# A change to a kernel

A Trainium2 kernel in raw Bass. Each change is traced through the code before it is run; then its result is given, and at the end why.

## The kernel

This version passes the check below. Parts that the changes do not touch are left out, as marked.

~~~python
from contextlib import ExitStack
import numpy as np
import concourse.bass as bass
from concourse import mybir
F32 = mybir.dt.float32
BF16 = mybir.dt.bfloat16
ACT = mybir.ActivationFunctionType
ALU = mybir.AluOpType
AX = mybir.AxisListType
P = 128
SEQS, S, D = 64, 64, 128
STREAMS = 4
NB = 8
NT = NB // 2
TOK = NB * S
STRIP = 32
GROUPS = SEQS // (STREAMS * NB)
# ... lines 18 to 24 left out
KV_FROM = ["xf", "kf", "kf", "xf", "cf", "cf", "xf", "xf"]
ORDER = {
    "PE": """
        0.0.0 x qm pq qpair0 qpair1 Qpar pk Kpar Kpair qf pv first nz length lm maskrow lrow A0 mx0 mx1 A1 mx2 mx3 nm
        maxrow mrow; 0.0.1 x qm pq qpair0 qpair1 Qpar pk Kpar Kpair qf pv first nz length lm maskrow lrow; 0.0.2 x qm
        pq qpair0 qpair1 Qpar pk Kpar Kpair qf pv; 0.0.0 B0 e0 e1 B1 v0 v1; 0.1.0 O0; 0.0.0 e2 e3 v2 v3; 0.1.0 O1;
# ... lines 31 to 48 stand in the diff
        up3 silu3 down addff nq q pq qpair0 qpair1 Qpar pk Kpar Kpair pv A0 mx0 mx1 A1 mx2 mx3 nm maxrow mrow B0 e0 e1
        B1 v0 v1; 0.4.0 O0; 0.3.0 e2 e3 v2 v3; 0.4.0 O1; 0.3.1 o wo addwo ctx x up0 silu0 up1 silu1 up2 silu2 up3
# ... lines 51 to 134 left out
    "ACT": """
        0.0.0 x qm pq qpair0 qpair1 Qpar pk Kpar Kpair qf pv first nz length lm maskrow lrow A0 mx0 mx1 A1 mx2 mx3 nm
        maxrow mrow; 0.0.1 x qm pq qpair0 qpair1 Qpar pk Kpar Kpair qf pv first nz length lm maskrow lrow; 0.0.2 x qm
        pq qpair0 qpair1 Qpar pk Kpar Kpair qf pv; 0.0.0 B0 e0 e1 B1 v0 v1; 0.1.0 O0; 0.0.0 e2 e3 v2 v3; 0.1.0 O1;
# ... lines 139 to 156 stand in the diff
        up3 silu3 down addff nq q pq qpair0 qpair1 Qpar pk Kpar Kpair pv A0 mx0 mx1 A1 mx2 mx3 nm maxrow mrow B0 e0 e1
# ... lines 158 to 242 left out
    "DVE": """
        0.0.0 x qm pq qpair0 qpair1 Qpar pk Kpar Kpair qf pv first nz length lm maskrow lrow A0 mx0 mx1 A1 mx2 mx3 nm
        maxrow mrow; 0.0.1 x qm pq qpair0 qpair1 Qpar pk Kpar Kpair qf pv first nz length lm maskrow lrow; 0.0.2 x qm
        pq qpair0 qpair1 Qpar pk Kpar Kpair qf pv; 0.0.0 B0 e0 e1 B1 v0 v1; 0.1.0 O0; 0.0.0 e2 e3 v2 v3; 0.1.0 O1;
# ... lines 247 to 264 stand in the diff
        up3 silu3 down addff nq q pq qpair0 qpair1 Qpar pk Kpar Kpair pv A0 mx0 mx1 A1 mx2 mx3 nm maxrow mrow B0 e0 e1
# ... lines 266 to 350 left out
    "POOL": """
        0.0.0 x qm pq qpair0 qpair1 Qpar pk Kpar Kpair qf pv first nz length lm maskrow lrow A0 mx0 mx1 A1 mx2 mx3 nm
        maxrow mrow; 0.0.1 x qm pq qpair0 qpair1 Qpar pk Kpar Kpair qf pv first nz length lm maskrow lrow; 0.0.2 x qm
        pq qpair0 qpair1 Qpar pk Kpar Kpair qf pv; 0.0.0 B0 e0 e1 B1 v0 v1; 0.1.0 O0; 0.0.0 e2 e3 v2 v3; 0.1.0 O1;
# ... lines 355 to 372 stand in the diff
        up3 silu3 down addff nq q pq qpair0 qpair1 Qpar pk Kpar Kpair pv A0 mx0 mx1 A1 mx2 mx3 nm maxrow mrow B0 e0 e1
# ... lines 374 to 459 left out
WEIGHTS = (["wq0", "wk0", "wv0", "wq1", "wk1", "wv1", "fc1", "fc2", "wq2", "wk2", "wv2", "wo2"]
# ... lines 461 to 464 left out
COLUMNS = (["fc1_b", "q2_g", "q2_b", "kv2_g", "kv2_b"] + [f"u2_b{c}" for c in range(4)]
           + ["q3_g", "q3_b", "q4_g", "q4_b", "q5_g", "q5_b"] + [f"u4_b{c}" for c in range(4)]
           + ["bq5", "bq6", "bq7", "bk5", "bk6", "bk7"])
ROWS = ["n1_g", "n1_b", "n2_g", "n2_b", "n3_g", "n3_b", "fc2_b", "bo2", "d2_b", "d4_b",
        "e6_g", "e7_g", "e8_g", "e6_b", "e7_b", "e8_b", "bv5", "bv6", "bv7", "bff6", "bff7", "bff8"]
SPLIT = ROWS[-6:]
# ... lines 471 to 475 left out
def constants():
# ... lines 477 to 489 left out
    half = (p // 16 % 2)[:, None] == np.arange(2)
# ... lines 491 to 504 left out
        self.group = 0
class Signal:
    def __init__(self, ctx, nc, section, name):
        self.sem, self.name = ctx.enter_context(nc.semaphore(name)), name
        self.section, self.count = section, 0
        self.events = section.counts["signals"][name] = {}
    def mark(self, *event, by=1):
        self.count += by
        self.events[event + (self.section.group,)] = self.count
        return self.sem, by
    def at(self, *event, ago=0):
        if not self.section.known:
            return self.sem, 0
        return self.sem, self.section.known["signals"][self.name][event + (self.section.group - ago,)]
class Banks:
# ... lines 520 to 522 left out
        self.section, self.uses, self.last, self.turn = section, [0] * len(BANKS), {}, {}
# ... lines 524 to 527 left out
        if self.section.known and k in self.last:
# ... lines 529 to 538 left out
    def ready(self, *use, ago=0):
        if not self.section.known:
            return self.filled[0], 0
        k, n = self.section.known["filled"][use + (self.section.group - ago,)]
        return self.filled[k], n
    def drain(self, use, signal, *event):
        sem, by = signal.mark(*event)
# ... lines 546 to 552 left out
def network(nc, x, ctx_in, weights, columns, rows, const32, const16, out, known):
    x_g = x.rearrange("(i s j p) t d -> i s (p t) j d", i=GROUPS, s=STREAMS, p=2)
    c_g = ctx_in.rearrange("(i s j p) t d -> i s (p t) j d", i=GROUPS, s=STREAMS, p=2)
    o_g = out.rearrange("(i s j p) t d -> i s (p t) j d", i=GROUPS, s=STREAMS, p=2)
    with ExitStack() as ctx:
        def sb(name, shape, dt=F32):
            return ctx.enter_context(nc.sbuf_tensor(name, shape, dt))
        def per_stream(name, shape, dt=F32):
            return [sb(f"{name}{s}", shape, dt) for s in range(STREAMS)]
        W_all = sb("W_all", [P, len(WEIGHTS), 128])
        cols = sb("cols", [P, len(COLUMNS)])
        half = sb("half", [P, 4])
        bkpar = sb("bkpar", [P, 3, 2])
        bqside = sb("bqside", [P, 3, 2])
        row = sb("row", [P, len(ROWS) - len(SPLIT), 128])
        split = sb("split", [3, len(SPLIT), 128], BF16)
        c32 = sb("c32", [P, sum(w for _, w in CONST32)])
        c16 = sb("c16", [P, sum(w for _, w in CONST16)], BF16)
# ... lines 571 to 579 left out
        def col(name):
            i = COLUMNS.index(name)
            return cols[:, i:i + 1]
# ... lines 583 to 586 left out
        def K32(name):
            return pick(c32, CONST32, name)
        def K16(name):
            return pick(c16, CONST16, name)
        Xin = per_stream("Xin", [P, NT, 128])
        C = per_stream("C", [P, NT, 128])
# ... lines 593 to 597 left out
        kf = per_stream("kf", [P, TOK])
        cf = [c.rearrange("p j c -> p (j c)") for c in C]
        of = kf
        KQ = per_stream("KQ", [P, 4 * TOK])
        QK = per_stream("QK", [P, 4 * TOK], BF16)
        hid = [b.rearrange("p (c t) -> p c t", c=4) for b in KQ]
        tnh = [b[:].bitcast(F32).rearrange("p (c t) -> p c t", c=2) for b in QK]
        Kpar, Qpair = ([b[:, k:k + 2 * TOK].rearrange("p (b h t) -> p b h t", b=NB, h=2) for b in KQ]
                       for k in (0, 2 * TOK))
        Qpar, Kpair = ([b[:, k:k + 2 * TOK].rearrange("p (b h t) -> p b h t", b=NB, h=2) for b in QK]
                       for k in (0, 2 * TOK))
# ... lines 609 to 611 left out
        V8 = per_stream("V8", [P, NB, 8, 2, 9])
        V2 = per_stream("V2", [P, NB, 2, 2, 33])
        mx = per_stream("mx", [P, NB * 8])
        nm8 = per_stream("nm8", [P, 4 * NB, 2, 2], BF16)
        nm2 = per_stream("nm2", [P, NB, 2, 2], BF16)
        lm8 = per_stream("lm8", [P, 4 * NB, 2, 2], BF16)
        lm2 = per_stream("lm2", [P, NB, 2, 2], BF16)
        mrow = per_stream("mrow", [P, 512], BF16)
        lrow = per_stream("lrow", [P, 512], BF16)
        nz = per_stream("nz", [P, NB * 8], BF16)
# ... lines 622 to 627 left out
        mv = [sb(f"mv{i}", [P, NT, 2]) for i in range(2 * STREAMS)]
        rstd = [sb(f"rstd{i}", [P, NT]) for i in range(2 * STREAMS)]
        ve = [sb(f"ve{i}", [P, NT]) for i in range(2 * STREAMS)]
# ... lines 631 to 635 left out
        expo = sb("expo", [P, 3, NT])
        section = Section(known)
        banks = Banks(ctx, nc, section)
        signals = {}
        def sig(name):
# ... lines 641 to 650 stand in the diff
        operand = sig("operand")
        probs = sig("probs")
# ... lines 653 to 716 stand in the diff
            return 2 if PAIRS[a] == 8 else 1
        def exps(a):
            return 2 * halves(a) if PAIRS[a] == 8 else 1
        def exp_number(a, s, v):
            return (section.group * STREAMS * sum(exps(i) for i in ATTS) + STREAMS * sum(exps(i) for i in range(a))
                    + s * exps(a) + v)
        kv_of = lambda a, s: {"xf": xf, "kf": kf, "cf": cf}[KV_FROM[a]][s]
        def kv_event(a, s):
            if KV_FROM[a] == "cf":
                return "ctx", 3, s
            if KV_FROM[a] == "kf":
# ... lines 728 to 731 left out
        def walk(engine, step):
            for run in ORDER[engine].split(";"):
                where, *names = run.split()
                section.group, a, s = map(int, where.split("."))
                for name in names:
                    step(name, a, s)
# ... lines 738 to 755 stand in the diff
                        sp.dma_start(o_g[section.group, s], X[s][:]).then_inc(*x_out[s].mark(by=16))
                for s in range(STREAMS):
                    sp.wait_ge(*x_out[s].at())
                    sp.wait_ge(*x_in[s].at())
                    sp.wait_ge(*c_in[s].at())
            @block.tensor
            def _(pe):
                def turn(src, use):
                    t = banks.take(pe, RING_M, *use)
                    for j in range(NT):
                        mm = pe.transpose(t[:, 128 * j:128 * j + 128], src[:, j, :], K32("ident"))
# ... lines 767 to 772 left out
                    mm.then_inc(*banks.full(*use))
# ... lines 774 to 786 stand in the diff
                        else:
                            pe.wait_ge(*pool.at("enc", a, s))
                        turn(X[s] if a else Xin[s], use)
# ... lines 790 to 798 left out
                    elif name == "fc1":
                        pe.wait_ge(*operand.at("x1", a, s))
                        feature_major(xf[s], "fc1", use)
                    elif name == "fc2":
                        pe.wait_ge(*operand.at("fc1", a, s))
# ... lines 804 to 920 left out
                def scores(kind, a, s, half, stationary, moving):
# ... lines 922 to 938 left out
                    for k in range(len(banked)):
                        last[2 * k + 1].then_inc(*banks.full(kind, a, s, 2 * half + k))
                def values(a, s, v):
# ... lines 942 to 944 left out
                    half = v // 2 if pairs == 8 else v
# ... lines 946 to 952 left out
                    for u in range(2) if pairs == 8 else (half,):
                        for side in range(2):
                            h = 4 * (v % 2) + 2 * u + side if pairs == 8 else side
                            for b in range(4):
                                r = slice(64 * (b % 2), 64 * (b % 2) + 64)
                                at = w * (pairs * (b // 2) + h)
                                mm = pe.matmul(outputs[0][r, at:at + w], p[:, u, b, side, :],
                                               V[:, 4 * half + b, h].rearrange("p r d -> p (r d)"),
                                               start=True, stop=True)
                    if pairs == 2 or v % 2:
                        mm.then_inc(*banks.full("O", a, s, half))
                outputs = [None]
                walk("PE", step)
            @block.scalar
            def _(act):
                def move(dst, src, use, *event, f=ACT.Copy, **kw):
                    act.wait_ge(*banks.ready(*use))
# ... lines 970 to 975 stand in the diff
                    if name[0] == "e":
# ... lines 977 to 980 left out
                        act.wait_ge(*banks.ready("B", a, s, v))
# ... lines 982 to 1038 left out
                def exp_done(n):
                    per_group = STREAMS * sum(exps(i) for i in ATTS)
                    ago = section.group - n // per_group
# ... lines 1042 to 1045 left out
            def _(dve):
# ... lines 1047 to 1058 left out
                def norm_affine(name, *tag):
# ... lines 1060 to 1067 left out
                    for j in range(NT):
                        dve.scalar_tensor_tensor(out=X[s][:, j, :], in0=Y[s][:, j, :], scalar=rstd[lane(tag)][:, j:j + 1],
                                                 in1=rowb(name + "_b"), op0=ALU.mult, op1=ALU.add
                                                 ).then_inc(*vec.mark(*tag))
                def absent(sums, a, s):
                    dve.scalar_tensor_tensor(out=kz[s].rearrange("p (j r) -> p j r", r=2),
                                             in0=sums[:].unsqueeze(2).broadcast_to((P, NT, 2)), scalar=0.0,
                                             in1=K32("half").unsqueeze(1).broadcast_to((P, NT, 2)),
                                             op0=ALU.is_equal, op1=ALU.mult).then_inc(*vec.mark("kz", a, s))
                def present(a, s, op, absolute):
                    dve.tensor_reduce(am[s][:], (X if a else Xin)[s][:], AX.X, op, apply_absolute_value=absolute
                                      ).then_inc(*vec.mark("am", a, s))
                    dve.wait_ge(*vec.at("am", a, s))
                    dve.tensor_scalar(qm[s][:], am[s][:], 0.0, None, ALU.not_equal).then_inc(*vec.mark("qm", a, s))
                def outputs(a, s, half):
# ... lines 1083 to 1087 left out
                    if a == 0 and half == 0 and section.group:
                        dve.wait_ge(*pool.at("enc", 8, s, ago=1))
                    dve.wait_ge(*banks.ready(*use))
                    dve.reciprocal(rd[s][:, two, 0:heads], t[:, :, :, dh]).then_inc(*vec.mark("rd", a, s, half))
                    dve.wait_ge(*vec.at("rd", a, s, half))
                    f = rd
                    if QUERYMASK[a]:
                        dve.tensor_tensor(rq[s][:, two, 0:heads], rd[s][:, two, 0:heads],
                                          qm[s][:, two].unsqueeze(2).broadcast_to((P, 2, heads)), ALU.mult
                                          ).then_inc(*vec.mark("rq", a, s, half))
                        dve.wait_ge(*vec.at("rq", a, s, half))
                        f = rq
# ... lines 1100 to 1107 stand in the diff
                            dve.wait_ge(*x_in[s].at())
                            present(a, s, ALU.max, True)
                            dve.wait_ge(*vec.at("qm", a, s))
                            dve.tensor_copy(m0[s][:], qm[s][:]).then_inc(*vec.mark("m0", s))
                        else:
                            dve.wait_ge(*(vec.at("down", 5, s) if a == 5 else pool.at("enc", a, s)))
                            present(a, s, ALU.add, False)
# ... lines 1115 to 1118 left out
                    elif name == "sum":
                        dve.wait_ge(*vec.at("O", a - 1, s, 1))
                        if a == 1 and section.group:
                            dve.wait_ge(*x_out[s].at(ago=1))
                        dve.tensor_tensor(X[s][:], (Xin if a == 1 else X)[s][:], O[s][:], ALU.add).then_inc(*vec.mark("sum", a, s))
# ... lines 1124 to 1130 left out
                    elif name == "nkv" and a == 1:
                        dve.wait_ge(*vec.at("qm", a, s))
                        dve.wait_ge(*c_in[s].at())
                        for j in range(NT):
                            dve.tensor_scalar(Y2[s][:, j, :], C[s][:, j, :], qm[s][:, j:j + 1], None, ALU.mult
                                              ).then_inc(*vec.mark("kv", a, s))
                    elif name == "kvstats":
                        moments(C[s], "kv", a, s)
                        dve.tensor_reduce(ac[s][:], C[s][:], AX.X, ALU.add).then_inc(*vec.mark("ac", a, s))
# ... lines 1140 to 1225 left out
                    elif name == "nm":
                        pairs = PAIRS[a]
                        dve.wait_ge(*vec.at("mx", a, s))
                        for h in range(2):
                            dst = (nm8 if pairs == 8 else nm2)[s][r[h], :, h, :]
                            src = mx[s][r[h], 0:NB * pairs].rearrange("p (n h) -> p n h", h=2)
                            dve.tensor_scalar(dst, src, -1.0, None, ALU.mult).then_inc(*vec.mark("nm", a, s))
                    elif name in ("lrow", "mrow"):
                        dst, done, use = (lrow, "lrow", ("maskrow", a, s)) if name == "lrow" else (
                            mrow, "mrow", ("maxrow", a, s))
                        dve.wait_ge(*banks.ready(*use))
                        n = 2 * NB * PAIRS[a]
                        dve.tensor_tensor(dst[s][0:n, :].rearrange("p (m t) -> p m t", m=8),
                                          banks.of(*use)[0:n, 0:S].unsqueeze(1).broadcast_to((n, 8, S)),
                                          K32("own")[0:n, :].unsqueeze(2).broadcast_to(
                                              (n, 8, S)), ALU.mult).then_inc(*banks.drain(use, vec, done, a, s))
                        if name == "lrow":
                            dve.tensor_tensor(kms[s][0:n], banks.of(*use)[0:n, 0:S].unsqueeze(1).broadcast_to((n, 2, S)),
                                              K32("rows")[0:n, :].unsqueeze(2).broadcast_to((n, 2, S)), ALU.mult
                                              ).then_inc(*banks.drain(use, vec, "kms", a, s))
                    elif name[0:2] == "mx":
                        v = int(name[2])
                        dve.wait_ge(*banks.ready("A", a, s, v))
# ... lines 1249 to 1251 left out
                                          AX.X, ALU.max).then_inc(*banks.drain(("A", a, s, v), vec, "mx", a, s))
# ... lines 1253 to 1258 stand in the diff
                    if not sample:
                        g_.tensor_scalar(ve[i][:], mv[i][:, :, 1], 1e-5, None, ALU.add).then_inc(*pool.mark("ve", *tag))
                        g_.wait_ge(*pool.at("ve", *tag))
                        g_.tensor_tensor(rstd[i][:], ve[i][:], expo[:, 0, :], ALU.pow
                                         ).then_inc(*pool.mark("rstd", *tag))
                        return
                    g_.tensor_scalar(ve[i][:], mv[i][:, :, 1], D / (D - 1.0), None, ALU.mult
                                     ).then_inc(*pool.mark("ve", *tag))
                    g_.wait_ge(*pool.at("ve", *tag))
                    g_.tensor_tensor(dev[s][:], ve[i][:], expo[:, 1, :], ALU.pow).then_inc(*pool.mark("dev", *tag))
                    g_.wait_ge(*pool.at("dev", *tag))
                    g_.tensor_scalar(ve[i][:], dev[s][:], 1e-8, None, ALU.add).then_inc(*pool.mark("deve", *tag))
                    g_.wait_ge(*pool.at("deve", *tag))
                    g_.tensor_tensor(rstd[i][:], ve[i][:], expo[:, 2, :], ALU.pow).then_inc(*pool.mark("rstd", *tag))
                def add_bias(name, a, s):
                    g_.tensor_tensor(X[s][:], X[s][:], rowb({("wo", 3): "bo2", ("down", 3): "d2_b", ("down", 5): "d4_b"}[
                        name, a]).unsqueeze(1).broadcast_to((P, NT, 128)), ALU.add
                        ).then_inc(*pool.mark("bias", name, a, s))
                def step(name, a, s):
                    if name == "sum":
                        deviation(a >= 6, "x1", a, s)
                    elif name == "z":
                        deviation(False, "n3", a, s)
                    elif name == "kvstats":
                        deviation(False, "kv", a, s)
                    elif name == "n3" or (name == "addwo" and a > 3) or (name == "addff" and a == 3):
                        deviation(False, "q", a, s)
                    elif name == "wo" and a == 3:
                        g_.wait_ge(*vec.at("q", 2, s))
                        add_bias(name, a, s)
                    elif name == "down":
                        g_.wait_ge(*(banks.ready("x", 3, s) if a == 3 else vec.at("q", a, s)))
                        add_bias(name, a, s)
                    elif name == "leaky":
                        g_.wait_ge(*vec.at("leaky", a, s))
                        g_.tensor_tensor(X[s][:], X[s][:], Y[s][:], ALU.add).then_inc(*pool.mark("enc", a, s))
                walk("POOL", step)
# ... lines 1296 to 1316 left out
def kernel(**inputs):
# ... lines 1318 to 1327 left out
        args = [nc.dram_tensor(n, a.shape, BF16 if n == "const16" else F32, kind="ExternalInput").ap()
                for n, a in arrays.items()]
        out = nc.dram_tensor("out", (SEQS, S, D), F32, kind="ExternalOutput").ap()
        return nc, network(nc, *args, out, known)
    _, known = build(None)
    nc, _ = build(known)
    result = run_bass_kernel_spmd(nc, [arrays], core_ids=[0])
    return result.results[0]["out"]
~~~

## The check

Each version is built for the chip and then run in the instruction-level simulator with its race detector on. The run must end, and the outputs must be finite and agree with the reference within bounds. A version can fail by a data race, a semaphore race, a deadlock, NaN or inf, wrong values, a read of memory that it has not written, or a refusal by the build. The simulator fills memory that was never written with NaN and refuses most reads of bytes that still belong to an earlier tile. The race detector takes semaphore waits and drains, with what follows from them, as order. Queue order serves between TensorE's matmuls and transposes, except in the row-tile case below; on another engine it does not order a compute instruction's write after an earlier compute instruction's read, whatever the distance. It also counts as data races, when nothing orders them, two engines on one PSUM bank and 32-partition quadrant, reads included; two matmuls from different row tiles of one tiling mode into one bank and quadrant; and two Pool instructions in which different Q7 cores both read or both write the same 16 partitions, the cores being counted from each operand's start partition. A wait on an engine's compute instruction covers its earlier compute instructions. Most reads of SBUF or PSUM bytes last written under another tensor's name are refused, padding included.

## Change 1, to the kernel above

~~~diff
--- before.py
+++ after.py
@@ -31,18 +31,18 @@
         0.0.1 A0 mx0 mx1 A1 mx2 mx3 nm maxrow mrow B0 e0 e1 B1 v0 v1; 0.1.1 O0; 0.0.1 e2 e3 v2 v3; 0.1.1 O1; 0.0.2
         first nz length lm maskrow lrow A0 mx0 mx1 A1 mx2 mx3 nm maxrow mrow B0 e0 e1 B1 v0 v1; 0.1.2 O0; 0.0.2 e2 e3
         v2 v3; 0.1.2 O1; 0.0.3 x qm pq qpair0 qpair1 Qpar pk Kpar Kpair qf pv first nz length lm maskrow lrow A0 mx0
-        mx1 A1 mx2 mx3 nm maxrow mrow B0 e0 e1 B1 v0 v1; 0.1.3 O0; 0.0.3 e2 e3 v2 v3; 0.1.3 O1; 0.1.0 sum n1 x1 nkv kv
-        pk Kpar Kpair pq qpair0 qpair1 qf first Qpar nz pv length lm maskrow lrow A0 mx0 mx1 A1 mx2 mx3 nm maxrow mrow
-        B0 e0 e1 B1 v0 v1; 0.2.0 O0; 0.1.0 e2 e3 v2 v3; 0.2.0 O1; 0.1.1 sum n1 x1 nkv kv pk Kpar Kpair pq qpair0
-        qpair1 qf first Qpar nz pv length lm maskrow lrow A0 mx0 mx1 A1 mx2 mx3 nm maxrow mrow B0 e0 e1 B1 v0 v1;
-        0.2.1 O0; 0.1.1 e2 e3 v2 v3; 0.2.1 O1; 0.1.2 sum n1 x1 nkv kv pk Kpar Kpair pq qpair0 qpair1 qf first Qpar nz
-        pv length lm maskrow lrow A0 mx0 mx1 A1 mx2 mx3 nm maxrow mrow B0 e0 e1 B1 v0 v1; 0.2.2 O0; 0.1.2 e2 e3 v2 v3;
-        0.2.2 O1; 0.1.3 sum n1 x1 nkv kv pk Kpar Kpair pq qpair0 qpair1 qf first Qpar nz pv length lm maskrow lrow A0
-        mx0 mx1 A1 mx2 mx3 nm maxrow mrow B0 e0 e1 B1 v0 v1; 0.2.3 O0; 0.1.3 e2 e3 v2 v3; 0.2.3 O1; 0.2.0 kvstats sum
-        nkv kv n1 pk Kpar Kpair pv x1 fc1 fc2 z n3 nq q pq qpair0 qpair1 Qpar A0 mx0 mx1 A1 mx2 mx3 nm maxrow mrow B0
-        e0 e1 B1 v0 v1; 0.3.0 O0; 0.2.0 e2 e3 v2 v3; 0.3.0 O1; 0.2.1 kvstats sum nkv kv n1 pk Kpar Kpair pv x1 fc1 fc2
-        z n3 nq q pq qpair0 qpair1 Qpar A0 mx0 mx1 A1 mx2 mx3 nm maxrow mrow B0 e0 e1 B1 v0 v1; 0.3.1 O0; 0.2.1 e2 e3
-        v2 v3; 0.3.1 O1; 0.2.2 kvstats sum nkv kv n1 pk Kpar Kpair pv x1 fc1 fc2 z n3 nq q pq qpair0 qpair1 Qpar A0
+        mx1 A1 mx2 mx3 nm maxrow mrow B0 e0 e1 B1 v0 v1; 0.1.3 O0; 0.0.3 e2 e3 v2 v3; 0.1.3 O1; 0.1.0 split sum n1 x1
+        nkv kv pk Kpar Kpair pq qpair0 qpair1 qf first Qpar nz pv length lm maskrow lrow A0 mx0 mx1 A1 mx2 mx3 nm
+        maxrow mrow B0 e0 e1 B1 v0 v1; 0.2.0 O0; 0.1.0 e2 e3 v2 v3; 0.2.0 O1; 0.1.1 sum n1 x1 nkv kv pk Kpar Kpair pq
+        qpair0 qpair1 qf first Qpar nz pv length lm maskrow lrow A0 mx0 mx1 A1 mx2 mx3 nm maxrow mrow B0 e0 e1 B1 v0
+        v1; 0.2.1 O0; 0.1.1 e2 e3 v2 v3; 0.2.1 O1; 0.1.2 sum n1 x1 nkv kv pk Kpar Kpair pq qpair0 qpair1 qf first Qpar
+        nz pv length lm maskrow lrow A0 mx0 mx1 A1 mx2 mx3 nm maxrow mrow B0 e0 e1 B1 v0 v1; 0.2.2 O0; 0.1.2 e2 e3 v2
+        v3; 0.2.2 O1; 0.1.3 sum n1 x1 nkv kv pk Kpar Kpair pq qpair0 qpair1 qf first Qpar nz pv length lm maskrow lrow
+        A0 mx0 mx1 A1 mx2 mx3 nm maxrow mrow B0 e0 e1 B1 v0 v1; 0.2.3 O0; 0.1.3 e2 e3 v2 v3; 0.2.3 O1; 0.2.0 kvstats
+        sum nkv kv n1 pk Kpar Kpair pv x1 fc1 fc2 z n3 nq q pq qpair0 qpair1 Qpar A0 mx0 mx1 A1 mx2 mx3 nm maxrow mrow
+        B0 e0 e1 B1 v0 v1; 0.3.0 O0; 0.2.0 e2 e3 v2 v3; 0.3.0 O1; 0.2.1 kvstats sum nkv kv n1 pk Kpar Kpair pv x1 fc1
+        fc2 z n3 nq q pq qpair0 qpair1 Qpar A0 mx0 mx1 A1 mx2 mx3 nm maxrow mrow B0 e0 e1 B1 v0 v1; 0.3.1 O0; 0.2.1 e2
+        e3 v2 v3; 0.3.1 O1; 0.2.2 kvstats sum nkv kv n1 pk Kpar Kpair pv x1 fc1 fc2 z n3 nq q pq qpair0 qpair1 Qpar A0
         mx0 mx1 A1 mx2 mx3 nm maxrow mrow B0 e0 e1 B1 v0 v1; 0.3.2 O0; 0.2.2 e2 e3 v2 v3; 0.3.2 O1; 0.2.3 kvstats sum
         nkv kv n1 pk Kpar Kpair pv x1 fc1 fc2 z n3 nq q pq qpair0 qpair1 Qpar A0 mx0 mx1 A1 mx2 mx3 nm maxrow mrow B0
         e0 e1 B1 v0 v1; 0.3.3 O0; 0.2.3 e2 e3 v2 v3; 0.3.3 O1; 0.3.0 o wo addwo ctx x up0 silu0 up1 silu1 up2 silu2
@@ -139,18 +139,18 @@
         0.0.1 A0 mx0 mx1 A1 mx2 mx3 nm maxrow mrow B0 e0 e1 B1 v0 v1; 0.1.1 O0; 0.0.1 e2 e3 v2 v3; 0.1.1 O1; 0.0.2
         first nz length lm maskrow lrow A0 mx0 mx1 A1 mx2 mx3 nm maxrow mrow B0 e0 e1 B1 v0 v1; 0.1.2 O0; 0.0.2 e2 e3
         v2 v3; 0.1.2 O1; 0.0.3 x qm pq qpair0 qpair1 Qpar pk Kpar Kpair qf pv first nz length lm maskrow lrow A0 mx0
-        mx1 A1 mx2 mx3 nm maxrow mrow B0 e0 e1 B1 v0 v1; 0.1.3 O0; 0.0.3 e2 e3 v2 v3; 0.1.3 O1; 0.1.0 sum n1 x1 nkv kv
-        pk Kpar Kpair pq qpair0 qpair1 qf first Qpar nz pv length lm maskrow lrow A0 mx0 mx1 A1 mx2 mx3 nm maxrow mrow
-        B0 e0 e1 B1 v0 v1; 0.2.0 O0; 0.1.0 e2 e3 v2 v3; 0.2.0 O1; 0.1.1 sum n1 x1 nkv kv pk Kpar Kpair pq qpair0
-        qpair1 qf first Qpar nz pv length lm maskrow lrow A0 mx0 mx1 A1 mx2 mx3 nm maxrow mrow B0 e0 e1 B1 v0 v1;
-        0.2.1 O0; 0.1.1 e2 e3 v2 v3; 0.2.1 O1; 0.1.2 sum n1 x1 nkv kv pk Kpar Kpair pq qpair0 qpair1 qf first Qpar nz
-        pv length lm maskrow lrow A0 mx0 mx1 A1 mx2 mx3 nm maxrow mrow B0 e0 e1 B1 v0 v1; 0.2.2 O0; 0.1.2 e2 e3 v2 v3;
-        0.2.2 O1; 0.1.3 sum n1 x1 nkv kv pk Kpar Kpair pq qpair0 qpair1 qf first Qpar nz pv length lm maskrow lrow A0
-        mx0 mx1 A1 mx2 mx3 nm maxrow mrow B0 e0 e1 B1 v0 v1; 0.2.3 O0; 0.1.3 e2 e3 v2 v3; 0.2.3 O1; 0.2.0 kvstats sum
-        nkv kv n1 pk Kpar Kpair pv x1 fc1 fc2 z n3 nq q pq qpair0 qpair1 Qpar A0 mx0 mx1 A1 mx2 mx3 nm maxrow mrow B0
-        e0 e1 B1 v0 v1; 0.3.0 O0; 0.2.0 e2 e3 v2 v3; 0.3.0 O1; 0.2.1 kvstats sum nkv kv n1 pk Kpar Kpair pv x1 fc1 fc2
-        z n3 nq q pq qpair0 qpair1 Qpar A0 mx0 mx1 A1 mx2 mx3 nm maxrow mrow B0 e0 e1 B1 v0 v1; 0.3.1 O0; 0.2.1 e2 e3
-        v2 v3; 0.3.1 O1; 0.2.2 kvstats sum nkv kv n1 pk Kpar Kpair pv x1 fc1 fc2 z n3 nq q pq qpair0 qpair1 Qpar A0
+        mx1 A1 mx2 mx3 nm maxrow mrow B0 e0 e1 B1 v0 v1; 0.1.3 O0; 0.0.3 e2 e3 v2 v3; 0.1.3 O1; 0.1.0 split sum n1 x1
+        nkv kv pk Kpar Kpair pq qpair0 qpair1 qf first Qpar nz pv length lm maskrow lrow A0 mx0 mx1 A1 mx2 mx3 nm
+        maxrow mrow B0 e0 e1 B1 v0 v1; 0.2.0 O0; 0.1.0 e2 e3 v2 v3; 0.2.0 O1; 0.1.1 sum n1 x1 nkv kv pk Kpar Kpair pq
+        qpair0 qpair1 qf first Qpar nz pv length lm maskrow lrow A0 mx0 mx1 A1 mx2 mx3 nm maxrow mrow B0 e0 e1 B1 v0
+        v1; 0.2.1 O0; 0.1.1 e2 e3 v2 v3; 0.2.1 O1; 0.1.2 sum n1 x1 nkv kv pk Kpar Kpair pq qpair0 qpair1 qf first Qpar
+        nz pv length lm maskrow lrow A0 mx0 mx1 A1 mx2 mx3 nm maxrow mrow B0 e0 e1 B1 v0 v1; 0.2.2 O0; 0.1.2 e2 e3 v2
+        v3; 0.2.2 O1; 0.1.3 sum n1 x1 nkv kv pk Kpar Kpair pq qpair0 qpair1 qf first Qpar nz pv length lm maskrow lrow
+        A0 mx0 mx1 A1 mx2 mx3 nm maxrow mrow B0 e0 e1 B1 v0 v1; 0.2.3 O0; 0.1.3 e2 e3 v2 v3; 0.2.3 O1; 0.2.0 kvstats
+        sum nkv kv n1 pk Kpar Kpair pv x1 fc1 fc2 z n3 nq q pq qpair0 qpair1 Qpar A0 mx0 mx1 A1 mx2 mx3 nm maxrow mrow
+        B0 e0 e1 B1 v0 v1; 0.3.0 O0; 0.2.0 e2 e3 v2 v3; 0.3.0 O1; 0.2.1 kvstats sum nkv kv n1 pk Kpar Kpair pv x1 fc1
+        fc2 z n3 nq q pq qpair0 qpair1 Qpar A0 mx0 mx1 A1 mx2 mx3 nm maxrow mrow B0 e0 e1 B1 v0 v1; 0.3.1 O0; 0.2.1 e2
+        e3 v2 v3; 0.3.1 O1; 0.2.2 kvstats sum nkv kv n1 pk Kpar Kpair pv x1 fc1 fc2 z n3 nq q pq qpair0 qpair1 Qpar A0
         mx0 mx1 A1 mx2 mx3 nm maxrow mrow B0 e0 e1 B1 v0 v1; 0.3.2 O0; 0.2.2 e2 e3 v2 v3; 0.3.2 O1; 0.2.3 kvstats sum
         nkv kv n1 pk Kpar Kpair pv x1 fc1 fc2 z n3 nq q pq qpair0 qpair1 Qpar A0 mx0 mx1 A1 mx2 mx3 nm maxrow mrow B0
         e0 e1 B1 v0 v1; 0.3.3 O0; 0.2.3 e2 e3 v2 v3; 0.3.3 O1; 0.3.0 o wo addwo ctx x up0 silu0 up1 silu1 up2 silu2
@@ -247,18 +247,18 @@
         0.0.1 A0 mx0 mx1 A1 mx2 mx3 nm maxrow mrow B0 e0 e1 B1 v0 v1; 0.1.1 O0; 0.0.1 e2 e3 v2 v3; 0.1.1 O1; 0.0.2
         first nz length lm maskrow lrow A0 mx0 mx1 A1 mx2 mx3 nm maxrow mrow B0 e0 e1 B1 v0 v1; 0.1.2 O0; 0.0.2 e2 e3
         v2 v3; 0.1.2 O1; 0.0.3 x qm pq qpair0 qpair1 Qpar pk Kpar Kpair qf pv first nz length lm maskrow lrow A0 mx0
-        mx1 A1 mx2 mx3 nm maxrow mrow B0 e0 e1 B1 v0 v1; 0.1.3 O0; 0.0.3 e2 e3 v2 v3; 0.1.3 O1; 0.1.0 sum n1 x1 nkv kv
-        pk Kpar Kpair pq qpair0 qpair1 qf first Qpar nz pv length lm maskrow lrow A0 mx0 mx1 A1 mx2 mx3 nm maxrow mrow
-        B0 e0 e1 B1 v0 v1; 0.2.0 O0; 0.1.0 e2 e3 v2 v3; 0.2.0 O1; 0.1.1 sum n1 x1 nkv kv pk Kpar Kpair pq qpair0
-        qpair1 qf first Qpar nz pv length lm maskrow lrow A0 mx0 mx1 A1 mx2 mx3 nm maxrow mrow B0 e0 e1 B1 v0 v1;
-        0.2.1 O0; 0.1.1 e2 e3 v2 v3; 0.2.1 O1; 0.1.2 sum n1 x1 nkv kv pk Kpar Kpair pq qpair0 qpair1 qf first Qpar nz
-        pv length lm maskrow lrow A0 mx0 mx1 A1 mx2 mx3 nm maxrow mrow B0 e0 e1 B1 v0 v1; 0.2.2 O0; 0.1.2 e2 e3 v2 v3;
-        0.2.2 O1; 0.1.3 sum n1 x1 nkv kv pk Kpar Kpair pq qpair0 qpair1 qf first Qpar nz pv length lm maskrow lrow A0
-        mx0 mx1 A1 mx2 mx3 nm maxrow mrow B0 e0 e1 B1 v0 v1; 0.2.3 O0; 0.1.3 e2 e3 v2 v3; 0.2.3 O1; 0.2.0 kvstats sum
-        nkv kv n1 pk Kpar Kpair pv x1 fc1 fc2 z n3 nq q pq qpair0 qpair1 Qpar A0 mx0 mx1 A1 mx2 mx3 nm maxrow mrow B0
-        e0 e1 B1 v0 v1; 0.3.0 O0; 0.2.0 e2 e3 v2 v3; 0.3.0 O1; 0.2.1 kvstats sum nkv kv n1 pk Kpar Kpair pv x1 fc1 fc2
-        z n3 nq q pq qpair0 qpair1 Qpar A0 mx0 mx1 A1 mx2 mx3 nm maxrow mrow B0 e0 e1 B1 v0 v1; 0.3.1 O0; 0.2.1 e2 e3
-        v2 v3; 0.3.1 O1; 0.2.2 kvstats sum nkv kv n1 pk Kpar Kpair pv x1 fc1 fc2 z n3 nq q pq qpair0 qpair1 Qpar A0
+        mx1 A1 mx2 mx3 nm maxrow mrow B0 e0 e1 B1 v0 v1; 0.1.3 O0; 0.0.3 e2 e3 v2 v3; 0.1.3 O1; 0.1.0 split sum n1 x1
+        nkv kv pk Kpar Kpair pq qpair0 qpair1 qf first Qpar nz pv length lm maskrow lrow A0 mx0 mx1 A1 mx2 mx3 nm
+        maxrow mrow B0 e0 e1 B1 v0 v1; 0.2.0 O0; 0.1.0 e2 e3 v2 v3; 0.2.0 O1; 0.1.1 sum n1 x1 nkv kv pk Kpar Kpair pq
+        qpair0 qpair1 qf first Qpar nz pv length lm maskrow lrow A0 mx0 mx1 A1 mx2 mx3 nm maxrow mrow B0 e0 e1 B1 v0
+        v1; 0.2.1 O0; 0.1.1 e2 e3 v2 v3; 0.2.1 O1; 0.1.2 sum n1 x1 nkv kv pk Kpar Kpair pq qpair0 qpair1 qf first Qpar
+        nz pv length lm maskrow lrow A0 mx0 mx1 A1 mx2 mx3 nm maxrow mrow B0 e0 e1 B1 v0 v1; 0.2.2 O0; 0.1.2 e2 e3 v2
+        v3; 0.2.2 O1; 0.1.3 sum n1 x1 nkv kv pk Kpar Kpair pq qpair0 qpair1 qf first Qpar nz pv length lm maskrow lrow
+        A0 mx0 mx1 A1 mx2 mx3 nm maxrow mrow B0 e0 e1 B1 v0 v1; 0.2.3 O0; 0.1.3 e2 e3 v2 v3; 0.2.3 O1; 0.2.0 kvstats
+        sum nkv kv n1 pk Kpar Kpair pv x1 fc1 fc2 z n3 nq q pq qpair0 qpair1 Qpar A0 mx0 mx1 A1 mx2 mx3 nm maxrow mrow
+        B0 e0 e1 B1 v0 v1; 0.3.0 O0; 0.2.0 e2 e3 v2 v3; 0.3.0 O1; 0.2.1 kvstats sum nkv kv n1 pk Kpar Kpair pv x1 fc1
+        fc2 z n3 nq q pq qpair0 qpair1 Qpar A0 mx0 mx1 A1 mx2 mx3 nm maxrow mrow B0 e0 e1 B1 v0 v1; 0.3.1 O0; 0.2.1 e2
+        e3 v2 v3; 0.3.1 O1; 0.2.2 kvstats sum nkv kv n1 pk Kpar Kpair pv x1 fc1 fc2 z n3 nq q pq qpair0 qpair1 Qpar A0
         mx0 mx1 A1 mx2 mx3 nm maxrow mrow B0 e0 e1 B1 v0 v1; 0.3.2 O0; 0.2.2 e2 e3 v2 v3; 0.3.2 O1; 0.2.3 kvstats sum
         nkv kv n1 pk Kpar Kpair pv x1 fc1 fc2 z n3 nq q pq qpair0 qpair1 Qpar A0 mx0 mx1 A1 mx2 mx3 nm maxrow mrow B0
         e0 e1 B1 v0 v1; 0.3.3 O0; 0.2.3 e2 e3 v2 v3; 0.3.3 O1; 0.3.0 o wo addwo ctx x up0 silu0 up1 silu1 up2 silu2
@@ -355,18 +355,18 @@
         0.0.1 A0 mx0 mx1 A1 mx2 mx3 nm maxrow mrow B0 e0 e1 B1 v0 v1; 0.1.1 O0; 0.0.1 e2 e3 v2 v3; 0.1.1 O1; 0.0.2
         first nz length lm maskrow lrow A0 mx0 mx1 A1 mx2 mx3 nm maxrow mrow B0 e0 e1 B1 v0 v1; 0.1.2 O0; 0.0.2 e2 e3
         v2 v3; 0.1.2 O1; 0.0.3 x qm pq qpair0 qpair1 Qpar pk Kpar Kpair qf pv first nz length lm maskrow lrow A0 mx0
-        mx1 A1 mx2 mx3 nm maxrow mrow B0 e0 e1 B1 v0 v1; 0.1.3 O0; 0.0.3 e2 e3 v2 v3; 0.1.3 O1; 0.1.0 sum n1 x1 nkv kv
-        pk Kpar Kpair pq qpair0 qpair1 qf first Qpar nz pv length lm maskrow lrow A0 mx0 mx1 A1 mx2 mx3 nm maxrow mrow
-        B0 e0 e1 B1 v0 v1; 0.2.0 O0; 0.1.0 e2 e3 v2 v3; 0.2.0 O1; 0.1.1 sum n1 x1 nkv kv pk Kpar Kpair pq qpair0
-        qpair1 qf first Qpar nz pv length lm maskrow lrow A0 mx0 mx1 A1 mx2 mx3 nm maxrow mrow B0 e0 e1 B1 v0 v1;
-        0.2.1 O0; 0.1.1 e2 e3 v2 v3; 0.2.1 O1; 0.1.2 sum n1 x1 nkv kv pk Kpar Kpair pq qpair0 qpair1 qf first Qpar nz
-        pv length lm maskrow lrow A0 mx0 mx1 A1 mx2 mx3 nm maxrow mrow B0 e0 e1 B1 v0 v1; 0.2.2 O0; 0.1.2 e2 e3 v2 v3;
-        0.2.2 O1; 0.1.3 sum n1 x1 nkv kv pk Kpar Kpair pq qpair0 qpair1 qf first Qpar nz pv length lm maskrow lrow A0
-        mx0 mx1 A1 mx2 mx3 nm maxrow mrow B0 e0 e1 B1 v0 v1; 0.2.3 O0; 0.1.3 e2 e3 v2 v3; 0.2.3 O1; 0.2.0 kvstats sum
-        nkv kv n1 pk Kpar Kpair pv x1 fc1 fc2 z n3 nq q pq qpair0 qpair1 Qpar A0 mx0 mx1 A1 mx2 mx3 nm maxrow mrow B0
-        e0 e1 B1 v0 v1; 0.3.0 O0; 0.2.0 e2 e3 v2 v3; 0.3.0 O1; 0.2.1 kvstats sum nkv kv n1 pk Kpar Kpair pv x1 fc1 fc2
-        z n3 nq q pq qpair0 qpair1 Qpar A0 mx0 mx1 A1 mx2 mx3 nm maxrow mrow B0 e0 e1 B1 v0 v1; 0.3.1 O0; 0.2.1 e2 e3
-        v2 v3; 0.3.1 O1; 0.2.2 kvstats sum nkv kv n1 pk Kpar Kpair pv x1 fc1 fc2 z n3 nq q pq qpair0 qpair1 Qpar A0
+        mx1 A1 mx2 mx3 nm maxrow mrow B0 e0 e1 B1 v0 v1; 0.1.3 O0; 0.0.3 e2 e3 v2 v3; 0.1.3 O1; 0.1.0 split sum n1 x1
+        nkv kv pk Kpar Kpair pq qpair0 qpair1 qf first Qpar nz pv length lm maskrow lrow A0 mx0 mx1 A1 mx2 mx3 nm
+        maxrow mrow B0 e0 e1 B1 v0 v1; 0.2.0 O0; 0.1.0 e2 e3 v2 v3; 0.2.0 O1; 0.1.1 sum n1 x1 nkv kv pk Kpar Kpair pq
+        qpair0 qpair1 qf first Qpar nz pv length lm maskrow lrow A0 mx0 mx1 A1 mx2 mx3 nm maxrow mrow B0 e0 e1 B1 v0
+        v1; 0.2.1 O0; 0.1.1 e2 e3 v2 v3; 0.2.1 O1; 0.1.2 sum n1 x1 nkv kv pk Kpar Kpair pq qpair0 qpair1 qf first Qpar
+        nz pv length lm maskrow lrow A0 mx0 mx1 A1 mx2 mx3 nm maxrow mrow B0 e0 e1 B1 v0 v1; 0.2.2 O0; 0.1.2 e2 e3 v2
+        v3; 0.2.2 O1; 0.1.3 sum n1 x1 nkv kv pk Kpar Kpair pq qpair0 qpair1 qf first Qpar nz pv length lm maskrow lrow
+        A0 mx0 mx1 A1 mx2 mx3 nm maxrow mrow B0 e0 e1 B1 v0 v1; 0.2.3 O0; 0.1.3 e2 e3 v2 v3; 0.2.3 O1; 0.2.0 kvstats
+        sum nkv kv n1 pk Kpar Kpair pv x1 fc1 fc2 z n3 nq q pq qpair0 qpair1 Qpar A0 mx0 mx1 A1 mx2 mx3 nm maxrow mrow
+        B0 e0 e1 B1 v0 v1; 0.3.0 O0; 0.2.0 e2 e3 v2 v3; 0.3.0 O1; 0.2.1 kvstats sum nkv kv n1 pk Kpar Kpair pv x1 fc1
+        fc2 z n3 nq q pq qpair0 qpair1 Qpar A0 mx0 mx1 A1 mx2 mx3 nm maxrow mrow B0 e0 e1 B1 v0 v1; 0.3.1 O0; 0.2.1 e2
+        e3 v2 v3; 0.3.1 O1; 0.2.2 kvstats sum nkv kv n1 pk Kpar Kpair pv x1 fc1 fc2 z n3 nq q pq qpair0 qpair1 Qpar A0
         mx0 mx1 A1 mx2 mx3 nm maxrow mrow B0 e0 e1 B1 v0 v1; 0.3.2 O0; 0.2.2 e2 e3 v2 v3; 0.3.2 O1; 0.2.3 kvstats sum
         nkv kv n1 pk Kpar Kpair pv x1 fc1 fc2 z n3 nq q pq qpair0 qpair1 Qpar A0 mx0 mx1 A1 mx2 mx3 nm maxrow mrow B0
         e0 e1 B1 v0 v1; 0.3.3 O0; 0.2.3 e2 e3 v2 v3; 0.3.3 O1; 0.3.0 o wo addwo ctx x up0 silu0 up1 silu1 up2 silu2
@@ -641,10 +641,8 @@
             if name not in signals:
                 signals[name] = Signal(ctx, nc, section, name)
             return signals[name]
-        setup = ctx.enter_context(nc.semaphore("setup"))
-        setdve = ctx.enter_context(nc.semaphore("setdve"))
-        loaded_w = ctx.enter_context(nc.semaphore("loaded_w"))
-        whole = KQ[0][0:3, 1024:1024 + len(SPLIT) * 128]
+        c32_in, c16_in, cols_in, split_in, row_in = (sig(n) for n in ("c32_in", "c16_in", "cols_in", "split_in", "row_in"))
+        w0_in, w_in = sig("w0_in"), sig("w_in")
         x_in = [sig(f"x_in{s}") for s in range(STREAMS)]
         c_in = [sig(f"c_in{s}") for s in range(STREAMS)]
         x_out = [sig(f"x_out{s}") for s in range(STREAMS)]
@@ -653,64 +651,6 @@
         vec = sig("vec")
         pool = sig("pool")
         banks.sems = {n: signals[n].sem for n in signals}
-        with nc.Block() as block:
-            @block.sync
-            def _(sp):
-                sp.dma_start(c32[:], const32).then_inc(loaded_w, 16)
-                sp.dma_start(c16[:], const16).then_inc(loaded_w, 16)
-                sp.dma_start(cols[:], columns).then_inc(loaded_w, 16)
-                sp.dma_start(W_all[:], weights.rearrange("p (n c) -> p n c", c=128)).then_inc(loaded_w, 16)
-                n = len(ROWS) - len(SPLIT)
-                sp.dma_start(row[:], rows[:, 0:n, :].broadcast_to((P, n, 128))).then_inc(loaded_w, 16)
-                sp.dma_start(whole.rearrange("p (n c) -> p n c", c=128),
-                             rows[:, n:, :].broadcast_to((3, len(SPLIT), 128))).then_inc(loaded_w, 16)
-                sp.wait_ge(loaded_w, 96)
-            @block.gpsimd
-            def _(g):
-                n = 0
-                for s in range(STREAMS):
-                    for buf in (nm8, nm2, lm8, lm2, V8, V2):
-                        g.memset(buf[s][:], 0.0).then_inc(setup, 1)
-                        n += 1
-                g.memset(expo[:, 0, :], -0.5).then_inc(setup, 1)
-                g.memset(expo[:, 1, :], 0.5).then_inc(setup, 1)
-                g.memset(expo[:, 2, :], -1.0).then_inc(setup, 1)
-                g.wait_ge(setup, n + 3)
-                for s in range(STREAMS):
-                    for par in range(2):
-                        rows_ = slice(64 * par, 64 * par + 64)
-                        g.memset(V8[s][rows_, :, :, par, 8:9], 1.0).then_inc(setup, 1)
-                        g.memset(V2[s][rows_, :, :, par, 32:33], 1.0).then_inc(setup, 1)
-                g.wait_ge(setup, n + 3 + 4 * STREAMS)
-            @block.vector
-            def _(v):
-                v.wait_ge(loaded_w, 96)
-                i = COLUMNS.index("u2_b0")
-                v.tensor_scalar(half[:], cols[:, i:i + 4], 0.5, None, ALU.mult).then_inc(setdve, 1)
-                for i in range(3):
-                    v.tensor_scalar(bkpar[:, i, :], K32("par2"), col(f"bk{5 + i}"), None, ALU.mult
-                                    ).then_inc(setdve, 1)
-                    v.tensor_scalar(bqside[:, i, :], K32("side2"), col(f"bq{5 + i}"), None, ALU.mult
-                                    ).then_inc(setdve, 1)
-                n = 7
-                size = len(SPLIT) * 128
-                rest = hid[0].rearrange("p c t -> p (c t)")[0:3, 0:size]
-                part = [hid[1 + k].rearrange("p c t -> p (c t)")[0:3, 0:size // 2].bitcast(BF16) for k in range(3)]
-                v.tensor_copy(part[0], whole).then_inc(setdve, 1)
-                v.wait_ge(setdve, n + 1)
-                v.tensor_tensor(rest, whole, part[0], ALU.subtract).then_inc(setdve, 1)
-                v.wait_ge(setdve, n + 2)
-                v.tensor_copy(part[1], rest).then_inc(setdve, 1)
-                v.wait_ge(setdve, n + 3)
-                v.tensor_tensor(part[2], rest, part[1], ALU.subtract).then_inc(setdve, 1)
-                sum_ = split[:].rearrange("p n c -> p (n c)")
-                v.tensor_scalar(sum_, part[0], K32("ident")[0:3, 0:1], None, ALU.mult).then_inc(setdve, 1)
-                for k in (1, 2):
-                    v.wait_ge(setdve, n + 4 + k)
-                    v.scalar_tensor_tensor(out=sum_, in0=part[k], scalar=K32("ident")[0:3, k:k + 1], in1=sum_,
-                                           op0=ALU.mult, op1=ALU.add).then_inc(setdve, 1)
-                v.wait_ge(setdve, n + 7)
-        nc.all_engine_barrier()
         def lane(tag):
             return tag[-1] + STREAMS * (tag[0] == "kv")
         def halves(a):
@@ -738,18 +678,33 @@
         with nc.Block() as block:
             @block.sync
             def _(sp):
-                for section.group in range(GROUPS):
+                section.group = 0
+                w = weights.rearrange("p (n c) -> p n c", c=128)
+                n = len(ROWS) - len(SPLIT)
+                sp.dma_start(c32[:], const32).then_inc(*c32_in.mark(by=16))
+                sp.dma_start(Xin[0][:], x_g[0, 0]).then_inc(*x_in[0].mark(by=16))
+                sp.dma_start(W_all[:, 0:3, :], w[:, 0:3, :]).then_inc(*w0_in.mark(by=16))
+                sp.dma_start(Xin[1][:], x_g[0, 1]).then_inc(*x_in[1].mark(by=16))
+                sp.dma_start(c16[:], const16).then_inc(*c16_in.mark(by=16))
+                for s in range(2, STREAMS):
+                    sp.dma_start(Xin[s][:], x_g[0, s]).then_inc(*x_in[s].mark(by=16))
+                for s in range(STREAMS):
+                    sp.dma_start(C[s][:], c_g[0, s]).then_inc(*c_in[s].mark(by=16))
+                sp.dma_start(cols[:], columns).then_inc(*cols_in.mark(by=16))
+                sp.dma_start(row[:], rows[:, 0:n, :].broadcast_to((P, n, 128))).then_inc(*row_in.mark(by=16))
+                sp.dma_start(W_all[:, 3:, :], w[:, 3:, :]).then_inc(*w_in.mark(by=16))
+                for k in range(len(SPLIT) // 2):
+                    sp.dma_start(kf[k][0:3, 0:256].rearrange("p (n c) -> p n c", c=128),
+                                 rows[:, n + 2 * k:n + 2 * k + 2, :].broadcast_to((3, 2, 128))
+                                 ).then_inc(*split_in.mark(by=16))
+                for section.group in range(1, GROUPS):
                     for s in range(STREAMS):
-                        if section.group:
-                            sp.wait_ge(*vec.at("sum", 1, s, ago=1))
+                        sp.wait_ge(*vec.at("sum", 1, s, ago=1))
                         sp.dma_start(Xin[s][:], x_g[section.group, s]).then_inc(*x_in[s].mark(by=16))
-                        if not section.group:
-                            sp.dma_start(C[s][:], c_g[section.group, s]).then_inc(*c_in[s].mark(by=16))
-                    if section.group:
-                        for s in range(STREAMS):
-                            sp.wait_ge(*banks.ready("pk", 5, s, ago=1))
-                            sp.wait_ge(*banks.ready("pv", 5, s, ago=1))
-                            sp.dma_start(C[s][:], c_g[section.group, s]).then_inc(*c_in[s].mark(by=16))
+                    for s in range(STREAMS):
+                        sp.wait_ge(*banks.ready("pk", 5, s, ago=1))
+                        sp.wait_ge(*banks.ready("pv", 5, s, ago=1))
+                        sp.dma_start(C[s][:], c_g[section.group, s]).then_inc(*c_in[s].mark(by=16))
                 for section.group in range(GROUPS):
                     for s in range(STREAMS):
                         sp.wait_ge(*pool.at("enc", 8, s))
@@ -774,13 +729,23 @@
                 def feature_major(src, name, use):
                     t = banks.take(pe, RING_M, *use)
                     pe.matmul(t[:, 0:TOK], W(name), src[:], start=True, stop=True).then_inc(*banks.full(*use))
+                def loaded(signal):
+                    if section.group == 0:
+                        pe.wait_ge(*signal.at())
                 def step(name, a, s):
                     use = (name, a, s)
+                    if name in ("pq", "pk", "pv"):
+                        loaded(w_in if a else w0_in)
+                    if name in ("length", "maskrow", "maxrow", "A0"):
+                        loaded(c16_in)
+                    if name in ("ff", "pv") and a >= 5:
+                        pe.wait_ge(*vec.at("split", ago=section.group))
                     if name == "ctx":
                         pe.wait_ge(*c_in[s].at())
                         turn(C[s], use)
                     elif name == "x":
                         if a == 0:
+                            pe.wait_ge(*c32_in.at(ago=section.group))
                             pe.wait_ge(*x_in[s].at())
                         elif a in (3, 5):
                             pe.wait_ge(*vec.at("wo" if a == 3 else "down", a, s))
@@ -970,6 +935,14 @@
                     act.activation(dst, src, f, **kw).then_inc(*banks.drain(use, operand, *event))
                 def step(name, a, s):
                     use = (name, a, s)
+                    if section.group == 0 and a == 0:
+                        act.wait_ge(*c32_in.at())
+                    if section.group == 0 and a == 2:
+                        act.wait_ge(*cols_in.at())
+                    if name == "kv" and a == 1 or (name, a) in (("up0", 3), ("Kpar", 5), ("qpair0", 5)):
+                        act.wait_ge(*vec.at("split", ago=section.group))
+                    if name == "pv" and a in (0, 5) and section.group == 0:
+                        act.wait_ge(*pool.at("zero", s))
                     full = banks.of(*use)[:, 0:TOK] if name in (
                         "ctx", "x", "x1", "q", "kv", "fc1", "o", "ff", "pk", "pq", "pv", "up0", "up1", "up2", "up3"
                     ) else None
@@ -1100,8 +1073,49 @@
                     dve.tensor_tensor(O[s][:, two].rearrange("p j (h d) -> p j h d", h=heads), t[:, :, :, 0:dh],
                                       f[s][:, two, 0:heads].unsqueeze(3).broadcast_to((P, 2, heads, dh)),
                                       ALU.mult).then_inc(*banks.drain(use, vec, "O", a, s, half))
+                def split_biases():
+                    dve.wait_ge(*c32_in.at())
+                    dve.wait_ge(*cols_in.at())
+                    i = COLUMNS.index("u2_b0")
+                    dve.tensor_scalar(half[:], cols[:, i:i + 4], 0.5, None, ALU.mult).then_inc(*vec.mark("half"))
+                    for i in range(3):
+                        dve.tensor_scalar(bkpar[:, i, :], K32("par2"), col(f"bk{5 + i}"), None, ALU.mult
+                                          ).then_inc(*vec.mark("bkpar"))
+                        dve.tensor_scalar(bqside[:, i, :], K32("side2"), col(f"bq{5 + i}"), None, ALU.mult
+                                          ).then_inc(*vec.mark("bqside"))
+                    dve.wait_ge(*split_in.at())
+                    n = len(SPLIT) // 2
+                    whole, rest = ([kf[k][0:3, c:c + 256] for k in range(n)] for c in (0, 256))
+                    part = [[kf[3][0:3, 128 * j:128 * j + 128].bitcast(BF16) for j in range(3)] for k in range(n)]
+                    for k in range(n):
+                        sum_ = split[:, 2 * k:2 * k + 2, :].rearrange("p n c -> p (n c)")
+                        dve.tensor_copy(part[k][0], whole[k]).then_inc(*vec.mark("part", k, 0))
+                        dve.wait_ge(*vec.at("part", k, 0))
+                        dve.tensor_tensor(rest[k], whole[k], part[k][0], ALU.subtract).then_inc(*vec.mark("rest", k))
+                        dve.wait_ge(*vec.at("rest", k))
+                        dve.tensor_copy(part[k][1], rest[k]).then_inc(*vec.mark("part", k, 1))
+                        dve.wait_ge(*vec.at("part", k, 1))
+                        dve.tensor_tensor(part[k][2], rest[k], part[k][1], ALU.subtract).then_inc(*vec.mark("part", k, 2))
+                        dve.tensor_scalar(sum_, part[k][0], K32("ident")[0:3, 0:1], None, ALU.mult
+                                          ).then_inc(*vec.mark("high", k))
+                        dve.wait_ge(*vec.at("high", k))
+                        dve.scalar_tensor_tensor(out=sum_, in0=part[k][1], scalar=K32("ident")[0:3, 1:2], in1=sum_,
+                                                 op0=ALU.mult, op1=ALU.add).then_inc(*vec.mark("middle", k))
+                        dve.wait_ge(*vec.at("middle", k))
+                        dve.scalar_tensor_tensor(out=sum_, in0=part[k][2], scalar=K32("ident")[0:3, 2:3], in1=sum_,
+                                                 op0=ALU.mult, op1=ALU.add).then_inc(*vec.mark("split"))
                 def step(name, a, s):
                     use = (name, a, s)
+                    if section.group == 0 and a == 0:
+                        dve.wait_ge(*c32_in.at())
+                    if section.group == 0 and a == 1:
+                        dve.wait_ge(*row_in.at())
+                    if name in ("nm", "lm", "km") and section.group == 0:
+                        dve.wait_ge(*pool.at("zero", s))
+                    if name in ("Qpar", "Kpair") and section.group == 0:
+                        dve.wait_ge(*c16_in.at())
+                    if name == "split":
+                        split_biases()
                     r = [slice(0, 64), slice(64, 128)]
                     if name == "qm":
                         if a == 0:
@@ -1253,6 +1267,18 @@
                 walk("DVE", step)
             @block.gpsimd
             def _(g_):
+                section.group = 0
+                for k, value in enumerate((-0.5, 0.5, -1.0)):
+                    g_.memset(expo[:, k, :], value).then_inc(*pool.mark("expo"))
+                g_.wait_ge(*pool.at("expo"))
+                for s in range(STREAMS):
+                    for buf in (nm8, lm8, nm2, lm2, V8, V2):
+                        g_.memset(buf[s][:], 0.0).then_inc(*pool.mark("blank", s))
+                    g_.wait_ge(*pool.at("blank", s))
+                    for par in range(2):
+                        rows_ = slice(64 * par, 64 * par + 64)
+                        g_.memset(V8[s][rows_, :, :, par, 8:9], 1.0).then_inc(*pool.mark("zero", s))
+                        g_.memset(V2[s][rows_, :, :, par, 32:33], 1.0).then_inc(*pool.mark("zero", s))
                 def deviation(sample, *tag):
                     s, i = tag[-1], lane(tag)
                     g_.wait_ge(*vec.at("mv", *tag))
~~~

### Trace

1. The hunks, in order.
- Four `ORDER` hunks: the token `split` is inserted at the head of run `0.1.0` for PE, ACT, DVE and POOL.
- Semaphores `setup`, `setdve` and `loaded_w` go, and so does the view `whole`. Signals `c32_in`, `c16_in`, `cols_in`, `split_in`, `row_in`, `w0_in` and `w_in` come.
- The setup block and `nc.all_engine_barrier()` are removed.
- SP: constant loads move into the main block, `W_all` loads in two parts, and bias rows load into `kf[k][0:3, 0:256]`.
- PE: waits on `w0_in`, `w_in`, `c16_in`, `c32_in` and `vec "split"`.
- ACT: waits on `c32_in`, `cols_in`, `vec "split"` and `pool "zero"`.
- DVE: new `split_biases` writes `half`, `bkpar`, `bqside`, `split`, `kf[0..2]` and `kf[3]`; new waits in `step`.
- POOL: memsets of `expo`, `nm8`, `lm8`, `nm2`, `lm2`, `V8` and `V2` move to the head of its stream.

2. Sizes. `NT` = 4, `TOK` = 512, `GROUPS` = 64 / 32 = 2, `len(SPLIT)` = 6, so `n` = 3 in `split_biases`. `kf[s]` is `[128, 512]` fp32. `whole[k]` is columns 0:256 of `kf[k]`, and `rest[k]` is columns 256:512. `part[k][j]` is 128 fp32 columns of `kf[3]` viewed as 256 bf16, ending at column 384. `sum_` is `[3, 256]` bf16. All shapes agree and lie in bounds. All operands are in SBUF from partition 0, and no new SBUF tensor is allocated.

3. The expression for `part` does not use `k`: `[[kf[3][0:3, 128 * j:128 * j + 128].bitcast(BF16) for j in range(3)] for k in range(n)]`. So `part[0][j]`, `part[1][j]` and `part[2][j]` are the same bytes. The old code ran the chain once over 768 columns and reused nothing. Is each rewrite now ordered after the reads of the previous trip?

4. Trip k = 0. Let c be the count of `vec` after the seven `half`, `bkpar` and `bqside` marks.
- Copy to `part0`: c+1, waited.
- `rest` reads `part0`: c+2, waited.
- Copy to `part1`: c+3, waited.
- Subtract writes `part2`: c+4, no wait of its own.
- `high` reads `part0`: c+5, waited, and this covers c+4.
- `middle` reads `part1`: c+6, waited.
- The last `scalar_tensor_tensor` reads `part2` and `sum_`: c+7, marked `"split"`, with no wait directly after it.
Every read after a write within the trip has a wait in front of it.

5. Trip k = 1.
- The copy to `part0` (c+8) follows c+7 with no wait. The readers of `part0` were c+2 and c+5, both under the wait on c+6. Instruction c+7 touches `part1` and `part0` not at all; it reads columns 256:384 of `kf[3]` and `split[:, 0:2]`, while the copy writes columns 0:128. The bytes are disjoint.
- `dve.wait_ge(*vec.at("part", k, 0))` then waits for c+8, and a wait on an engine's compute instruction covers its earlier compute instructions, so c+7 is complete.
- The copy to `part1` (c+10) comes after reader c+6, which was waited.
- The write to `part2` (c+11) comes after reader c+7, covered by the wait on c+8.
Trip k = 2 repeats this with offsets of 14. `Signal.mark` overwrites the key, so `vec.at("split")` is c+21, the last instruction. The reuse of `part` is ordered.

6. `split_in` receives three DMAs of 16 each under one key, so `split_in.at()` is 48. The Trainium skill, "DMA: Bandwidth & Descriptors", warns that DMAs sharing a semaphore can fill each other's count. The only wait is for 48, which needs all three complete. Each other new signal carries one DMA and is waited at 16. `x_in[s]` reaches 16 in group 0 and 32 in group 1, the second load behind `vec.at("sum", 1, s, ago=1)`.

7. Who else touches `kf` before `split`? The DMAs write `kf[0..2]` at the start with no wait. `KV_FROM[0]` is `"xf"`, so layer 0 takes no keys from `kf`. The first use as keys is a = 1, and ACT step `kv` now has `act.wait_ge(*vec.at("split", ago=section.group))`, which follows both the DMAs (through the wait for 48) and all DVE scratch use. The alias `of = kf` is written at step `o`, first seen in run `0.3.0`, later in the ACT stream than that wait. The lines for steps `qf` and `first` are left out.

8. Can the new waits close a cycle? `split_biases` waits on `c32_in`, `cols_in` and `split_in`, all issued by SP before its first wait. ACT waits on `split` at `0.1.0 kv`, and DVE reaches `split` after `0.1.3 O1`, whose inputs precede `kv` in every order. POOL memsets wait only on themselves. The token `split` on PE, ACT and POOL must match no branch: the printed tests (`name[0] == "e"`, the POOL chain) do not match it; the remaining PE and ACT branches are left out. Key lookups hold: `loaded` acts in group 0 only, and `ago=section.group` maps to group 0.

9. The barrier's waits, buffer by buffer.
- `c32`: PE waits before `turn` at `0.0.0 x`; ACT and DVE wait at every a = 0 step.
- `W_all[:, 0:3]` holds `wq0`, `wk0`, `wv0`, waited at `pq` for a = 0. The remainder is waited at `0.1.0 pk`, ahead of `fc1`.
- `c16`: PE waits from `length`, DVE from `Qpar`. Whether ACT, or DVE at `qpair0`, or PE at `first`, reads `c16` earlier lies in lines left out.
- `cols`: DVE waits in `split_biases`. ACT waits at a = 2 steps, and its wait on `split` at `0.1.0 kv` already follows the load. The first column name is `fc1_b`, a layer 2 value.
- `row`: DVE waits at the first a = 1 step, `0.1.0 O0`, before `n1`. POOL `add_bias` waits on `vec.at("q", 2, s)`, which follows that wait.
- `half`, `bkpar`, `bqside`, `split`: ACT and PE wait on `"split"`. DVE readers sit behind later waits on `vec`.

10. POOL memsets. `expo` is waited on POOL itself before `deviation` reads it. For each stream the six blanks are waited, then four fills of 1.0 write disjoint bytes. Fills with `par` = 1 start at partition 64 and follow fills that start at partition 0. With cores counted from the start partition, cores 0 to 3 serve both, on different partitions. Could the fill on `V8[s][64:128]` (core 0 on partitions 64 to 79) meet the next stream's blank (core 4 there) with no wait? Those two write different tensors, and the removed block's wait separated them while the new loop does not. The stated rule names partitions; it does not say whether different bytes count. The `par` = 0 and `par` = 1 fills never share partitions. This pair stays a possible race.

11. Consumers of the memsets. ACT waits `pool.at("zero", s)` at `pv`, and DVE at `nm`, `lm`, `km`. PE reads `V8` in `values` after `B` and `e` steps, which follow ACT's `pv`. PE reads of `lm8` and `nm8` follow the DVE writes that waited.

12. Weighing. The printed lines show no certain fault. The riskiest new access is the rewrite of `part[k][2]` in `kf[3]`, closed by `dve.wait_ge(*vec.at("part", k, 0))`. Open points are the unwaited fill and blank pair of step 10 and early readers of `c16` in lines left out; either would appear as a data race. The forecast is a pass, with moderate confidence.

Verdict before the run: it passes the check (chance of passing: 60 in 100).

### Result

The version failed with a data race.

~~~text
RaceCondition: Serialization hazard (Pool instruction with Q7 core 0 writing SBUF partitions 64-79 then Pool instruction with Q7 core 4 writing SBUF partitions 64-79): the earlier instruction is Pool instruction #17 and engine Pool is only synchronized with Pool instructions through #13 when the current instruction issues; two Q7 cores both reading, or both writing, the same 16 SBUF partitions at the same time can corrupt data and hang the Pool engine (seen on trn2 hardware). Make the Pool engine wait for the earlier instruction's completion before it issues the current one.
Earlier instruction:
I-19599 :  PL Memset out=[dt.float32@V20_set+67649:[[1056, 64], [66, 16]]] mode=Const constant=1065353216  update:S[pool]++1
Current instruction:
I-19600 :  PL Memset out=[dt.bfloat16@nm81_set:[[128, 128], [1, 128]]] mode=Const constant=0  update:S[pool]++1
~~~

## Trying a fix

Step 10 of the trace found this fault. Instruction #17 is the stream 0 fill of `V20` on partitions 64-127, past the synchronized #13; the `nm81` memset is stream 1's first blank. Pool must wait for each stream's `"zero"` fills before the next stream's blanks.

~~~diff
--- before.py
+++ after.py
@@ -1280,4 +1280,5 @@
                         g_.memset(V8[s][rows_, :, :, par, 8:9], 1.0).then_inc(*pool.mark("zero", s))
                         g_.memset(V2[s][rows_, :, :, par, 32:33], 1.0).then_inc(*pool.mark("zero", s))
+                    g_.wait_ge(*pool.at("zero", s))
                 def deviation(sample, *tag):
                     s, i = tag[-1], lane(tag)
~~~

The wait takes the count of the stream's last fill, so it covers all four fills before the next blank, or before the first `deviation`. It adds no increment, leaves every other count alone and depends only on earlier Pool memsets, so it closes no cycle. What remains is a second fault that the first one may have hidden, such as an early reader of `c16` in lines left out. A pass is likely. Chance of passing: 82 in 100.

The patched version passed the check.

The run confirms that completion waits after the fills remove the race, and no second fault showed; the patched version was not run on a chip. It cures the fault and gives up the overlap of one stream's fills with the next stream's blanks. The wait after the last stream likely adds nothing, since DVE's `nm` in run `0.0.3` already waits for `"zero"`. Blanking all streams first, then one wait, would also do.

## Why change 1 failed

The deciding rule comes from the check's statement: two Pool instructions that nothing orders, in which different cores write the same 16 partitions, with no exemption for different tensors. Before the change all blanks came first, and `g.wait_ge(setup, n + 3)` stood between them and the fills. The Trainium skill, "GPSIMD Engine Reference", confirms that consecutive Pool instructions are no barrier between cores on a chip.

The trace in hindsight. Step 10 reached the boundary and let it go: "The stated rule names partitions; it does not say whether different bytes count." The rule as printed has, for writes that nothing orders, one condition, different cores both writing the same 16 partitions, and none on tensors or bytes. The step had both the cores and the missing wait, which meets the rule at the first boundary, from s = 0 to s = 1. Step 12 then ranked this as an open point and named the rewrite of `part[k][2]` as the riskiest access. Its sentence "The printed lines show no certain fault" is false: the memset loop and the check's rule, both printed, settle this pair.

Step 4's "waited" counts hold on recount. The other open point, early readers of `c16`, stands unchanged in the patched version, so the check found no race there.

To carry over. When Pool memsets are regrouped or a wait between them is dropped, compare the start partitions of each unwaited pair, including across loop trips. A write starting at partition 64 and a write starting at partition 0 that covers the same partitions need a completion wait, direct or through another engine, or an explicit drain between them, even on different tensors. The rule holds in the same way for two reads.
